# A change to a kernel

A Trainium2 kernel in raw Bass. Each change is traced through the code before it is run; then its result is given, and at the end why.

## The inputs

From the reference program:

~~~python
kernel_name = 'mk_vit_tower_d1_tok_img768_r4_a4e7ed'
~~~

The reference program's inputs, by name, type and shape:

~~~text
x: float32 [16, 3, 64, 64]
L0_tok_W0: float32 [64, 48]
L0_tok_b0: float32 [64]
L0_tok_W1: float32 [64, 192]
L0_tok_b1: float32 [64]
L0_tok_W2: float32 [64, 768]
L0_tok_b2: float32 [64]
L0_tok_Wf: float32 [192, 192]
L0_tok_bf: float32 [192]
L0_tok_idx0: int32 [4096]
L0_tok_idx1: int32 [1024]
L0_tok_idx2: int32 [256]
L0_attn_w_qkv: float32 [192, 576]
L0_attn_w_out: float32 [192, 192]
L0_attn_b_out: float32 [192]
L0_attn_ln_g: float32 [192]
L0_attn_ln_b: float32 [192]
L0_ffn_Wr: float32 [16, 192]
L0_ffn_W1: float32 [16, 192, 768]
L0_ffn_b1: float32 [16, 768]
L0_ffn_W2: float32 [16, 768, 192]
L0_ffn_b2: float32 [16, 192]
~~~

## The kernel

This version passes the check below. Parts that the changes do not touch are left out, as marked.

~~~python
import concourse.bass as bass
# ... lines 2 to 9 stand in the diff
    B, T, E = out.shape
    TT = T // P
    NT = B * TT
    GP = 16
    C0, C1, C2 = (a.shape[1] // B for a in (x0, x1, x2))
    T1, T2 = idx1.shape[0] // GP, idx2.shape[0] // GP
    EM = w0t.shape[1]
# ... lines 17 to 23 stand in the diff
    TOPK = 2
    NTILE = TOPK * NT + NE - 1
    ROW = E + 2
    ID, GATE = E, E + 1
    EPS = 1e-5
# ... lines 29 to 34 stand in the diff
        def sb(name, shape, dt=fp32):
            return ctx.enter_context(nc.sbuf_tensor(name, shape, dt))
        def ps(name, shape):
            return ctx.enter_context(nc.psum_tensor(name, shape, fp32))
# ... lines 39 to 61 stand in the diff
        lng_b = sb("lng_b", [P, E])
# ... lines 63 to 70 stand in the diff
            def part(shape, dt=fp32):
# ... lines 72 to 77 stand in the diff
                if dt != fp32:
                    a = a.bitcast(dt)
                names = "abcd"[:len(shape) - 1]
                if len(shape) == 2:
                    return a
# ... lines 83 to 98 stand in the diff
        st1 = sb("st1", [P, TT, 6])
        mv1 = sb("mv1", [P, TT, 2])
        rs1 = sb("rs1", [P, TT])
# ... lines 102 to 113 stand in the diff
        onT = sb("onT", [KH, 2 * T])
# ... lines 115 to 132 left out
        iota = sb("iota", [P, NTILE])
# ... lines 134 to 164 left out
        BK = ps("BK", [P, 8, 512])
        S, ST, M0, M1 = BK[:, 0:HU, :], BK[:, HU:2 * HU, :], BK[:, 6, :], BK[:, 7, :]
        H = [BK[:, 2 * p:2 * p + 2, :].rearrange("p b n -> p (b n)")[:, 0:FF] for p in range(2)]
# ... lines 168 to 195 stand in the diff
        def moe_loads(sp):
            sp.wait_ge(s["r_tab"], 1)
            sp.wait_ge(s["sc2"], 16 * NT)
            sp.wait_ge(s["sc1"], 16 * NT)
# ... lines 200 to 288 left out
        def moe_vector(dve):
            done = [0]
# ... lines 291 to 378 left out
        def moe_gpsimd(pool):
# ... lines 380 to 382 left out
            pool.wait_ge(s["pool_r"], B)
# ... lines 384 to 386 left out
            pool.wait_ge(s["r_gate2"], 1)
# ... lines 388 to 394 stand in the diff
                pool.wait_ge(s["m_y"], t + 1)
                pool.wait_ge(s[f"m_meta{p}"], 16 * k + 16)
                wait_prev(pool, s["m_add"], 16 * t)
                nc.gpsimd.tensor_tensor(yg8[p][:, :], ysum[p][:, :], meta[p][:, 1:2].to_broadcast([P, E]),
                                        ALU.mult).then_inc(s["m_yg"], 1)
# ... lines 400 to 410 left out
            with pool.Fori(1, NTILE // 2) as k:
                add(2 * k, k, 0)
                add(2 * k + 1, k, 1)
            add(NTILE - 1, NTILE // 2, 0, more=False)
# ... lines 415 to 430 stand in the diff
                (lnb_b[:, :], ln_b.partition_broadcast(P)),
            ]
# ... lines 433 to 466 stand in the diff
                last.then_inc(s["pe_xT"], 1)
# ... lines 468 to 474 stand in the diff
                    last = nc.tensor.matmul(M0[0:T2, EM:2 * EM], x12T[:, at + c * T2:at + (c + 1) * T2],
# ... lines 476 to 486 stand in the diff
                for c in range(TT):
                    o = M0[:, c * E:(c + 1) * E]
                    nc.tensor.matmul(o, y01[:, c * P:(c + 1) * P], wfa[:, :], start=True, stop=False)
                    last = nc.tensor.matmul(o, y2[:, c * P:(c + 1) * P], wfb[:, :], start=False, stop=True)
                last.then_inc(s["pe_h"], 1)
            def f_x1T(n):
                pe.wait_ge(s["dve_x1"], n + 1)
                for c in range(2):
                    for t in range(TT):
# ... lines 496 to 552 stand in the diff
                    pe.wait_ge(s["dve_v"], i + 1)
                pe.wait_ge(s["act_exp"], U * i + u + 1)
# ... lines 555 to 560 left out
            def b_oT(j, t):
                if t == 0:
                    pe.wait_ge(s["act_oT"], U * j + U)
                else:
                    pe.wait_ge(s["dve_on"], TT * j + t)
                for u in range(U):
                    last = transpose(M1[:, u * HU * 32:(u + 1) * HU * 32], oT[:, u, t * P:(t + 1) * P], HU * 32)
                last.then_inc(s["pe_oT"], 1)
            def b_onT(j):
                pe.wait_ge(s["dve_on"], TT * j + TT)
                for c in range(2):
                    for t in range(TT):
                        f = on[:, t, :, :].rearrange("p h d -> p (h d)")
                        last = transpose(M1[0:KH, (c * TT + t) * P:(c * TT + t + 1) * P],
                                         f[:, c * KH:(c + 1) * KH], P)
                last.then_inc(s["pe_onT"], 1)
            def b_y(j):
# ... lines 578 to 584 left out
            def b_x2T(j):
                pe.wait_ge(s["dve_x2"], j + 1)
                for c in range(2):
                    for t in range(TT):
                        last = transpose(M1[0:KH, (c * TT + t) * P:(c * TT + t + 1) * P],
                                         x2c[:, t, c * KH:(c + 1) * KH], P)
                last.then_inc(s["pe_x2T"], 1)
            def b_lg(j):
                pe.wait_ge(s["act_x2T"], j + 1)
# ... lines 594 to 597 left out
                                                start=(c == 0), stop=(c == 1))
# ... lines 599 to 676 stand in the diff
        def _(act):
            act.wait_ge(s["ld_const"], n_const)
# ... lines 679 to 690 stand in the diff
                wait_prev(act, s["pe_h"], n)
                nc.scalar.activation(y01[:, :], M0[:, 0:T], ACT.Identity, bias=bias01[:, :])
                nc.scalar.activation(y2[0:EM, :], M0[0:EM, T:2 * T], ACT.Identity, bias=bias2[:, :]) \
                    .then_inc(s["act_y"], 1)
            def f_x1T(n):
                act.wait_ge(s["pe_x1T"], n + 1)
# ... lines 697 to 714 stand in the diff
                nc.scalar.activation(pT[u % 2][:, :, :], ST[:, :, :], ACT.Exp).then_inc(s["act_exp"], 1)
            def a_oT(i, u):
                act.wait_ge(s["pe_pv"], U * i + u + 1)
                if u == 0:
                    wait_prev(act, s["pe_oT"], TT * i)
                nc.scalar.activation(oT[:, u, :], M1[0:HU * 32, 0:T], ACT.Copy).then_inc(s["act_oT"], 1)
            def b_onT(j):
                act.wait_ge(s["pe_onT"], j + 1)
                wait_prev(act, s["pe_yat"], j)
                nc.scalar.activation(onT[:, :], M1[0:KH, :], ACT.Copy).then_inc(s["act_onT"], 1)
            def b_x2T(j):
                act.wait_ge(s["pe_x2T"], j + 1)
                wait_prev(act, s["pe_lg"], j)
                nc.scalar.activation(x2T[:, :], M1[0:KH, :], ACT.Copy).then_inc(s["act_x2T"], 1)
            def step(i, p, tok, att, clo):
# ... lines 730 to 774 stand in the diff
                last.then_inc(done_st, 1)
                apart(dve)
# ... lines 777 to 785 left out
            def f_h(n):
                dve.wait_ge(s["pe_h"], n + 1)
                dst = hr[:, ds(TT * n, TT), :]
# ... lines 789 to 791 left out
                dve.wait_ge(s["dve_h"], n + 1)
# ... lines 793 to 795 left out
            def f_x1(n):
                dve.wait_ge(s["pool_rs1"], n + 1)
# ... lines 798 to 808 stand in the diff
                nc.vector.tensor_copy(v[p][:, :, :, 0:HD],
                                      M0[:, 0:TT * E].rearrange("p (t h d) -> p t h d", t=TT, d=HD)) \
# ... lines 811 to 827 stand in the diff
                    wait_prev(dve, s["pe_onT"], j)
                m = M1[:, 0:HEADS * 32].rearrange("p (h d) -> p h d", d=32)
                nc.vector.reciprocal(rden[:, t, :], m[:, :, HD]).then_inc(s["dve_rden"], 1)
                dve.wait_ge(s["dve_rden"], TT * j + t + 1)
# ... lines 832 to 834 left out
            def b_yb(j):
# ... lines 836 to 858 left out
            def b_lg(j):
                dve.wait_ge(s["pe_lg"], j + 1)
                nc.vector.tensor_copy(lg[:, ds(TT * j, TT), :], M1[:, 0:TT * NE].rearrange("p (t e) -> p t e", e=NE)) \
# ... lines 862 to 899 stand in the diff
        def _(pool):
# ... lines 901 to 905 left out
                .then_inc(s["pool_init"], 1)
# ... lines 907 to 915 stand in the diff
                                             bass.IndirectOffsetOnAxis(i1[:, g:g + 1], 0)).then_inc(s["ga1"], 16)
            pool.wait_ge(s["ld_idx0"], 16)
            for c in range(TT):
                for g in range(GP):
# ... lines 920 to 930 stand in the diff
                    .then_inc(s["pool_xs"], 1)
            def rsqrt(rs, mv, var, ready, free, added, done, n):
                pool.wait_ge(ready, n + 1)
                wait_prev(pool, free, n)
# ... lines 935 to 944 stand in the diff
                    rsqrt(rs1, mv1, var1, s["dve_mv1"], s["dve_x1"], s["pool_var1"], s["pool_rs1"], n)
                if clo:
                    hj = hr[:, ds(TT * j, TT), :]
                    pool.wait_ge(s["dve_yn"], j + 1)
                    nc.gpsimd.tensor_tensor(yg[:, :, :], yn[:, :, :], lng_b[:, :].unsqueeze(1).to_broadcast([P, TT, E]),
                                            ALU.mult).then_inc(s["pool_ln"], 1)
                    pool.wait_ge(s["pool_ln"], 2 * j + 1)
                    nc.gpsimd.tensor_tensor(yl[:, :, :], yg[:, :, :], lnb_b[:, :].unsqueeze(1).to_broadcast([P, TT, E]),
# ... lines 953 to 960 stand in the diff
            over_images(pool, step)
# ... lines 962 to 973 left out
def kernel(**inputs):
# ... lines 975 to 980 left out
    B, C, H, _ = x.shape
    T, P = 256, 128
# ... lines 983 to 987 left out
    arrays = {
# ... lines 989 to 995 left out
        "ew1": a["L0_ffn_W1"], "eb1": a["L0_ffn_b1"], "ew2": a["L0_ffn_W2"], "eb2": a["L0_ffn_b2"],
# ... lines 997 to 1003 stand in the diff
    nc = bacc.Bacc("TRN2", target_bir_lowering=False, num_devices=1)
# ... lines 1005 to 1010 left out
~~~

## The check

Each version is built for the chip and then run in the instruction-level simulator with its race detector on. The run must end, and the outputs must be finite and agree with the reference within bounds. A version can fail by a data race, a semaphore race, a deadlock, NaN or inf, wrong values, a read of memory that it has not written, or a refusal by the build. The simulator fills memory that was never written with NaN and refuses most reads of bytes that still belong to an earlier tile.

## Change 1, to the kernel above

~~~diff
--- before.py
+++ after.py
@@ -2,8 +2,8 @@
 from concourse import mybir
 from contextlib import ExitStack
 def vit_tower(nc, x0, x1, x2, w0t, w1t, w2t, b012, wft, bf, idx0, idx1, idx2, w_qkv, w_out, b_out, ln_g, ln_b,
-              wrt, ew1, eb1, ew2, eb2, c_ident, c_tri, c_interp1, c_interp2, c_kone, c_iota, out):
-    fp32, i32 = mybir.dt.float32, mybir.dt.int32
+              wrt, ew1, eb1, ew2, eb2, c_ident, c_tri, c_interp1, c_interp2, c_iota, out):
+    fp32, bf16, i32 = mybir.dt.float32, mybir.dt.bfloat16, mybir.dt.int32
     ALU, ACT, AX = mybir.AluOpType, mybir.ActivationFunctionType, mybir.AxisListType
     ds = bass.ds
     P = 128
@@ -17,7 +17,11 @@
     KH = E // 2
     HD, HEADS = 16, E // 16
     U, HU = 4, HEADS // 4
-    G = HEADS // 4
+    HH = HEADS // 2
+    NPART = 3
+    QPART, KPART = (0, 0, 1, 1, 0, 2), (0, 1, 0, 1, 2, 0)
+    KS = len(QPART) * HD
+    KM = KS + NPART
     NX1, NX2 = GP * C1 // KH, GP * C2 // KH
     NE, DM, FF = ew1.shape
     FC = FF // P
@@ -29,6 +33,8 @@
     SCALE = 1.0 / HD ** 0.5
     HILO = 512 // P
     xs_d = nc.dram_tensor("slot_rows", (NTILE * P, ROW), fp32).ap()
+    g2_d = nc.dram_tensor("level2_patches", (idx2.shape[0], x2.shape[1]), fp32).ap()
+    qk_d = nc.dram_tensor("qk_parts", (2, 2, NPART, E, T), bf16).ap()
     acc_d = nc.dram_tensor("acc_rows", (NT * P + P, E), fp32).ap()
     ctx = ExitStack()
     with ctx:
@@ -39,23 +45,22 @@
         def sem(name):
             return ctx.enter_context(nc.semaphore(name))
         ident = sb("ident", [P, P])
+        ident16 = sb("ident16", [P, P], bf16)
         tri = sb("tri", [P, P])
         ones = sb("ones", [P, P])
-        kone = sb("kone", [P, 1])
         mhalf = sb("mhalf", [P, TT])
         epsc = sb("epsc", [P, TT])
-        m1c = sb("m1c", [T1, T])
-        m2c = sb("m2c", [T2, T])
-        w0s = sb("w0s", [GP * C0, EM])
+        bd = sb("bd", [P, P])
+        rr = sb("rr", [P, T])
+        bd2 = sb("bd2", [P, EM])
+        rr2 = sb("rr2", [P, T])
         w1s = sb("w1s", [KH, NX1, EM])
         w2s = sb("w2s", [KH, NX2, EM])
         bias01 = sb("bias01", [P, 1])
         bias2 = sb("bias2", [EM, 1])
         wfa = sb("wfa", [P, E])
         wfb = sb("wfb", [EM + 1, E])
-        wq = sb("wq", [KH, 2, G * P])
-        wk = sb("wk", [KH, 2, G * P])
-        wv = sb("wv", [KH, 2, E])
+        wqkv = sb("wqkv", [KH, 2, 3 * E])
         wo = sb("wo", [KH, 2, E])
         wr = sb("wr", [KH, 2, NE])
         bout_b = sb("bout_b", [P, E])
@@ -63,8 +68,11 @@
         lnb_b = sb("lnb_b", [P, E])
         i0 = sb("i0", [P, TT, GP], i32)
         i1 = sb("i1", [T1, GP], i32)
-        i2 = sb("i2", [T2, GP], i32)
-        n_shared = GP * B * (C2 + C1 + TT * C0)
+        i2 = sb("i2", [P, T2 * GP // P], i32)
+        g1 = sb("g1", [T1, GP, B * C1])
+        g0 = sb("g0", [P, TT, GP, B * C0])
+        g2 = sb("g2", [P, T2 * GP // P, B * C2])
+        n_shared = 17000
         shared = sb("shared", [P, n_shared])
         def carve():
             at = [0]
@@ -72,6 +80,8 @@
                 n = 1
                 for d in shape[1:]:
                     n *= d
+                if dt == bf16:
+                    n //= 2
                 a = shared[0:shape[0], at[0]:at[0] + n]
                 at[0] += n
                 assert at[0] <= n_shared
@@ -83,16 +93,10 @@
                 return a.rearrange(f"p ({' '.join(names)}) -> p {' '.join(names)}",
                                    **dict(zip(names[1:], shape[2:])))
             return part
-        early = carve()
-        g2 = early([T2, GP, B * C2])
-        g1 = early([T1, GP, B * C1])
-        g0 = early([P, TT, GP, B * C0])
         xs0 = sb("xs0", [P, TT, GP, C0])
         xs1 = sb("xs1", [T1, GP, C1])
-        xs2 = sb("xs2", [T2, GP, C2])
-        x0T = sb("x0T", [GP * C0, T])
+        xs2 = [sb(f"xs2{p}", [T2, GP, C2]) for p in range(2)]
         x12T = sb("x12T", [KH, NX1 * T1 + NX2 * T2])
-        o12 = sb("o12", [T1, 2 * EM])
         y01 = sb("y01", [P, T])
         y2 = sb("y2", [EM + 1, T])
         hr = sb("hr", [P, NT, E])
@@ -102,12 +106,17 @@
         var1 = sb("var1", [P, TT])
         xn1 = sb("xn1", [P, TT, E])
         x1T = sb("x1T", [KH, 2, T])
-        qT = [sb(f"qT{p}", [P, G, T]) for p in range(2)]
-        kT = [sb(f"kT{p}", [P, G, T]) for p in range(2)]
+        early = carve()
+        qk = early([KH, 2, NPART, 2, T], bf16)
+        qkr = [early([KH, 2 * T]) for which in range(2)]
+        qs = [early([KM, HEADS, T], bf16) for p in range(2)]
+        ks = [early([KM, HEADS, T], bf16) for p in range(2)]
         v = [sb(f"v{p}", [P, TT, HEADS, 2 * HD]) for p in range(2)]
-        negmax = sb("negmax", [P, TT, HEADS, 32])
-        qa = sb("qa", [P, G, T])
-        pT = [sb(f"pT{p}", [P, HU, 2 * T]) for p in range(2)]
+        negmax = sb("negmax", [P, TT, HEADS])
+        nmr = sb("nmr", [P, 2, TT, HH])
+        nm = sb("nm", [P, 2, TT, NPART, HH], bf16)
+        nmT = sb("nmT", [NPART * HH, 2, T], bf16)
+        pT = [early([P, HU, 2 * T]) for p in range(2)]
         oT = sb("oT", [HU * 32, U, T])
         rden = sb("rden", [P, TT, HEADS])
         on = sb("on", [P, TT, HEADS, HD])
@@ -168,28 +177,35 @@
         XT = [BK[:, 4 + p, :] for p in range(2)]
         Y = [BK[:, 6 + p, 0:E] for p in range(2)]
         names = ("ld_const ld_idx0 ld_idx1 ld_idx2 ga0 ga1 ga2 ld_w dve_init pool_init pool_zero ld_pad pool_xs "
-                 "pe_xT pe_o12 pe_y pe_h pe_x1T pe_q01 pe_q2k0 pe_k12 pe_v pe_s pe_nmT pe_st pe_pv "
-                 "pe_oT pe_onT pe_yat pe_x2T pe_lg act_xT act_o12 act_y act_x1T act_q01 act_q2k0 act_exp "
-                 "act_oT act_onT act_x2T dve_max dve_qa dve_on dve_rden dve_h dve_st1 dve_mv1 dve_x1 dve_k12 dve_v "
+                 "pe_xT pe_o12 pe_y pe_h pe_x1T pe_q pe_k pe_v pe_s pe_nmT pe_st pe_pv "
+                 "pe_oT pe_onT pe_yat pe_x2T pe_lg act_xT act_o12 act_y act_x1T act_q act_k act_nmT act_exp "
+                 "act_oT act_onT act_x2T dve_max dve_nmp dve_nm dve_on dve_rden dve_h dve_st1 dve_mv1 dve_x1 dve_q dve_k dve_q3 dve_k3 pool_q pool_k dve_v "
                  "dve_yb dve_st2 dve_mv2 dve_yn dve_st3 dve_mv3 dve_x2 dve_lg pool_rs1 pool_rs2 pool_rs3 "
-                 "pool_var1 pool_var2 pool_var3 pool_ln pool_h2 pool_r st_acc "
+                 "ld_xs20 ld_xs21 st_g2 st_qk0 st_qk1 ld_qk0 ld_qk1 ld_mx0 ld_mx1 pool_var1 pool_var2 pool_var3 pool_ln pool_h2 pool_r st_acc "
                  "r_dve r_ls r_exp r_cnt pe_rank pe_tot r_slot r_gate1 r_gate2 r_tab sc1 sc2 "
                  "m_x0 m_x1 m_wa0 m_wa1 m_wb0 m_wb1 m_b0 m_b1 m_tr m_xT m_s1 m_gelu m_s2 m_y m_yg m_add m_meta0 m_meta1 out_done").split()
         s = {n: sem(n) for n in names}
-        n_const = 20 * 16
+        N_QK = 16 * 2 * len(QPART)
+        n_const = 16 * 16
         block = ctx.enter_context(nc.Block())
         def over_images(eng, step):
             step(-1, 1, True, False, False)
             step(0, 0, True, True, False)
             step(1, 1, True, True, True)
             step(2, 0, True, True, True)
-            with eng.Fori(1, (B - 2) // 2) as k:
+            with eng.Fori(1, B // 2 - 2) as k:
                 step(2 * k + 1, 1, True, True, True)
                 step(2 * k + 2, 0, True, True, True)
+            step(B - 3, (B - 3) % 2, True, True, True)
+            step(B - 2, (B - 2) % 2, True, True, True)
             step(B - 1, (B - 1) % 2, False, True, True)
             step(B, B % 2, False, False, True)
         def apart(eng):
             eng.wait_ge(s["ld_const"], n_const)
+        def more(n):
+            return not isinstance(n, int) or n + 1 < B
+        def half(i, p):
+            return (i - p) // 2
         def wait_prev(eng, which, count):
             if not (isinstance(count, int) and count <= 0):
                 eng.wait_ge(which, count)
@@ -388,7 +404,7 @@
             for t in range(NT):
                 nc.gpsimd.indirect_dma_start(xs_d, bass.IndirectOffsetOnAxis(slot[1][:, t:t + 1], 0),
                                              xrow[:, t, :], None).then_inc(s["sc2"], 16)
-            pool.wait_ge(s["st_acc"], 16 * B)
+            pool.wait_ge(s["st_acc"], 16)
             def load_meta(t, p):
                 pool.dma_start(meta[p][:, :], xs_d[ds(t * P, P), E:ROW]).then_inc(s[f"m_meta{p}"], 16)
             def add(t, k, p, more=True):
@@ -415,16 +431,15 @@
         @block.sync
         def _(sp):
             sp.dma_start(i0[:, :, :], idx0.rearrange("(c p g) -> p c g", c=TT, g=GP)).then_inc(s["ld_idx0"], 16)
-            sp.dma_start(i2[:, :], idx2.rearrange("(p g) -> p g", g=GP)).then_inc(s["ld_idx2"], 16)
+            sp.dma_start(i2[:, :], idx2.rearrange("(p c) -> p c", p=P)).then_inc(s["ld_idx2"], 16)
             sp.dma_start(i1[:, :], idx1.rearrange("(p g) -> p g", g=GP)).then_inc(s["ld_idx1"], 16)
             consts = [
-                (ident[:, :], c_ident), (tri[:, :], c_tri), (kone[:, :], c_kone), (m1c[:, :], c_interp1),
-                (m2c[:, :], c_interp2), (iota[:, :], c_iota), (w0s[:, :], w0t),
+                (ident[:, :], c_ident), (tri[:, :], c_tri), (iota[:, :], c_iota),
                 (w1s[:, :, :], w1t.rearrange("(c p) e -> p c e", p=KH)),
                 (w2s[:, :, :], w2t.rearrange("(c p) e -> p c e", p=KH)),
                 (bias01[:, :], b012[0:P, :]), (bias2[:, :], b012[P:P + EM, :]),
                 (wfa[:, :], wft[0:P, :]), (wfb[0:EM, :], wft[P:E, :]), (wfb[EM:EM + 1, :], bf),
-                (wv[:, :, :], w_qkv[:, 2 * E:3 * E].rearrange("(c p) n -> p c n", p=KH)),
+                (wqkv[:, :, :], w_qkv.rearrange("(c p) n -> p c n", p=KH)),
                 (wo[:, :, :], w_out.rearrange("(c p) n -> p c n", p=KH)),
                 (wr[:, :, :], wrt.rearrange("(c p) n -> p c n", p=KH)),
                 (bout_b[:, :], b_out.partition_broadcast(P)), (lng_b[:, :], ln_g.partition_broadcast(P)),
@@ -433,34 +448,66 @@
             for dst, src in consts:
                 sp.dma_start(dst, src).then_inc(s["ld_const"], 16)
             sp.wait_ge(s["dve_init"], 1)
-            for dst, at in ((wq, 0), (wk, E)):
-                for c in range(2):
-                    sp.dma_start(dst[:, c, :].rearrange("p (h d) -> p h d", d=32)[:, :, 0:HD],
-                                 w_qkv[c * KH:(c + 1) * KH, at:at + E].rearrange("p (h d) -> p h d", d=HD)) \
-                        .then_inc(s["ld_w"], 16)
+            for dst, src in ((bd[0:GP * C0, 0:EM], w0t), (rr[P - T1:P, :], c_interp1), (rr2[0:T2, :], c_interp2)):
+                sp.dma_start(dst, src).then_inc(s["ld_w"], 16)
             sp.wait_ge(s["pool_init"], 3)
             sp.dma_start(xs_d.rearrange("(t p) n -> p t n", p=P),
                          padrow[:, :].unsqueeze(1).to_broadcast([P, NTILE, ROW])).then_inc(s["ld_pad"], 16)
             sp.dma_start(acc_d[NT * P:NT * P + P, :], padrow[:, 0:E]).then_inc(s["ld_pad"], 16)
-            with sp.Fori(0, B) as j:
-                sp.wait_ge(s["pool_r"], j + 1)
-                sp.dma_start(acc_d[ds(j * T, T), :].rearrange("(t p) e -> p t e", p=P),
-                             hr[:, ds(TT * j, TT), :]).then_inc(s["st_acc"], 16)
+            def a_mx(i, p, v):
+                sp.wait_ge(s["act_nmT"], 2 * i + v + 1)
+                for part in range(NPART):
+                    sp.dma_start(qs[p][KS + part:KS + part + 1, v * HH:(v + 1) * HH, :],
+                                 nmT[part * HH:(part + 1) * HH, v, :]).then_inc(s[f"ld_mx{p}"], 16)
+            def f_qk(n, p, m):
+                apart(sp)
+                sp.wait_ge(s["dve_k3"], n + 1)
+                wait_prev(sp, s["pe_st"], U * (n - 1))
+                sp.dma_start(qk_d[p].rearrange("a b (c r) t -> r a b c t", r=KH), qk[:, :, :, :, :]) \
+                    .then_inc(s[f"st_qk{p}"], 16)
+                sp.wait_ge(s[f"st_qk{p}"], 16 * m + 16)
+                for dst, a, parts in ((qs[p], 0, QPART), (ks[p], 1, KPART)):
+                    for r, b in enumerate(parts):
+                        sp.dma_start(dst[r * HD:(r + 1) * HD, :, :],
+                                     qk_d[p, a, b].rearrange("(h d) t -> d h t", d=HD)) \
+                            .then_inc(s[f"ld_qk{p}"], 16)
+            def f_xs2(n, p):
+                wait_prev(sp, s["pe_xT"], n - 1)
+                sp.dma_start(xs2[p][:, :, :], g2_d.rearrange("(t g) (b c) -> b t g c", g=GP, c=C2)[ds(n, 1)]
+                             .rearrange("a t g c -> (a t) g c")).then_inc(s[f"ld_xs2{p}"], 16)
+            def step(i, p, tok, att, clo):
+                if tok and more(i + 1):
+                    f_xs2(i + 2, p)
+                if att:
+                    a_mx(i, p, 0)
+                    a_mx(i, p, 1)
+                if tok:
+                    f_qk(i + 1, 1 - p, half(i + 1, 1 - p))
+            sp.wait_ge(s["ga2"], 16 * (T2 * GP // P))
+            sp.dma_start(g2_d.rearrange("(p c) n -> p c n", p=P), g2[:, :, :]).then_inc(s["st_g2"], 16)
+            sp.wait_ge(s["st_g2"], 16)
+            f_xs2(0, 0)
+            over_images(sp, step)
+            sp.wait_ge(s["pool_r"], B)
+            sp.dma_start(acc_d[0:NT * P, :].rearrange("(t p) e -> p t e", p=P), hr[:, :, :]).then_inc(s["st_acc"], 16)
             moe_loads(sp)
         @block.tensor
         def _(pe):
             pe.wait_ge(s["ld_const"], n_const)
-            pe.wait_ge(s["ld_w"], 64)
-            pe.wait_ge(s["dve_init"], 2)
+            pe.wait_ge(s["ld_w"], 48)
+            pe.wait_ge(s["dve_init"], 3)
             def transpose(dst, src, n):
                 return nc.tensor.matmul(dst, src, ident[0:n, 0:n], start=True, stop=True, is_transpose=True)
-            def f_xT(n):
+            def f_xT(n, p):
+                if isinstance(n, int) and n == 0:
+                    pe.wait_ge(s["pool_xs"], 1)
+                    pe.wait_ge(s["ld_xs20"], 16)
                 for c in range(TT):
                     transpose(M0[0:GP * C0, c * P:(c + 1) * P], xs0[:, c, :, :].rearrange("p g c -> p (g c)"), P)
                 f = xs1[:, :, :].rearrange("p g c -> p (g c)")
                 for c in range(NX1):
                     transpose(M0[0:KH, T + c * T1:T + (c + 1) * T1], f[:, c * KH:(c + 1) * KH], T1)
-                f = xs2[:, :, :].rearrange("p g c -> p (g c)")
+                f = xs2[p][:, :, :].rearrange("p g c -> p (g c)")
                 at = T + NX1 * T1
                 for c in range(NX2):
                     last = transpose(M0[0:KH, at + c * T2:at + (c + 1) * T2], f[:, c * KH:(c + 1) * KH], T2)
@@ -468,7 +515,7 @@
             def f_o12(n):
                 pe.wait_ge(s["act_xT"], n + 1)
                 for c in range(NX1):
-                    nc.tensor.matmul(M0[0:T1, 0:EM], x12T[:, c * T1:(c + 1) * T1], w1s[:, c, :],
+                    nc.tensor.matmul(M0[P - T1:P, 0:EM], x12T[:, c * T1:(c + 1) * T1], w1s[:, c, :],
                                      start=(c == 0), stop=(c == NX1 - 1))
                 at = NX1 * T1
                 for c in range(NX2):
@@ -476,11 +523,9 @@
                                             w2s[:, c, :], start=(c == 0), stop=(c == NX2 - 1))
                 last.then_inc(s["pe_o12"], 1)
             def f_y(n):
-                apart(pe)
                 pe.wait_ge(s["act_o12"], n + 1)
-                nc.tensor.matmul(M0[0:EM, 0:T], w0s[:, :], x0T[:, :], start=True, stop=True)
-                nc.tensor.matmul(M0[EM:2 * EM, 0:T], o12[:, 0:EM], m1c[:, :], start=True, stop=True)
-                nc.tensor.matmul(M0[0:EM, T:2 * T], o12[0:T2, EM:2 * EM], m2c[:, :], start=True, stop=True) \
+                nc.tensor.matmul(M0[:, 0:T], bd[:, :], rr[:, :], start=True, stop=True)
+                nc.tensor.matmul(M0[0:EM, T:2 * T], bd2[:, :], rr2[:, :], start=True, stop=True) \
                     .then_inc(s["pe_y"], 1)
             def f_h(n):
                 pe.wait_ge(s["act_y"], n + 1)
@@ -496,57 +541,47 @@
                         last = transpose(M0[0:KH, (c * TT + t) * P:(c * TT + t + 1) * P],
                                          xn1[:, t, c * KH:(c + 1) * KH], P)
                 last.then_inc(s["pe_x1T"], 1)
-            def project(dst, w, g):
-                for c in range(2):
-                    last = nc.tensor.matmul(dst, w[:, c, g * P:(g + 1) * P], x1T[:, c, :],
-                                            start=(c == 0), stop=(c == 1))
-                return last
-            def f_q01(n):
-                pe.wait_ge(s["act_x1T"], n + 1)
-                project(M0[:, 0:T], wq, 0)
-                project(M0[:, T:2 * T], wq, 1).then_inc(s["pe_q01"], 1)
-            def f_q2k0(n):
-                pe.wait_ge(s["act_q01"], n + 1)
-                project(M0[:, 0:T], wq, 2)
-                project(M0[:, T:2 * T], wk, 0).then_inc(s["pe_q2k0"], 1)
-            def f_k12(n):
-                pe.wait_ge(s["act_q2k0"], n + 1)
-                project(M0[:, 0:T], wk, 1)
-                project(M0[:, T:2 * T], wk, 2).then_inc(s["pe_k12"], 1)
+            def f_qk(n, which, free, done):
+                pe.wait_ge(free, n + 1)
+                for h in range(2):
+                    at = which * E + h * KH
+                    for c in range(2):
+                        last = nc.tensor.matmul(M0[0:KH, h * T:(h + 1) * T], wqkv[:, c, at:at + KH], x1T[:, c, :],
+                                                start=(c == 0), stop=(c == 1))
+                last.then_inc(done, 1)
             def f_v(n):
-                pe.wait_ge(s["dve_k12"], n + 1)
+                pe.wait_ge(s["dve_k"], n + 1)
                 for t in range(TT):
                     for c in range(2):
                         last = nc.tensor.matmul(M0[:, t * E:(t + 1) * E], x1T[:, c, t * P:(t + 1) * P],
-                                                wv[:, c, :], start=(c == 0), stop=(c == 1))
+                                                wqkv[:, c, 2 * E:3 * E], start=(c == 0), stop=(c == 1))
                 last.then_inc(s["pe_v"], 1)
             def a_s(i, p, u):
                 if u == 0:
-                    pe.wait_ge(s["act_q2k0"], i + 1)
-                    pe.wait_ge(s["dve_k12"], i + 1)
+                    pe.wait_ge(s[f"ld_qk{p}"], N_QK * half(i, p) + N_QK)
                 wait_prev(pe, s["dve_max"], U * i + u)
                 for t in range(TT):
                     for a in range(HU):
-                        g, r = divmod(HU * u + a, 4)
-                        rows = slice(32 * r, 32 * r + 32)
-                        last = nc.tensor.matmul(S[:, a, t * T:(t + 1) * T], qT[p][rows, g, t * P:(t + 1) * P],
-                                                kT[p][rows, g, :], start=True, stop=True)
+                        h = HU * u + a
+                        last = nc.tensor.matmul(S[:, a, t * T:(t + 1) * T], qs[p][0:KS, h, t * P:(t + 1) * P],
+                                                ks[p][0:KS, h, :], start=True, stop=True)
                 last.then_inc(s["pe_s"], 1)
-            def a_nmT(i, g):
-                pe.wait_ge(s["dve_max"], U * i + g + 2)
+            def a_nmT(i, v):
+                pe.wait_ge(s["dve_nm"], 2 * i + v + 1)
                 for t in range(TT):
-                    last = transpose(M1[:, t * P:(t + 1) * P],
-                                     negmax[:, t, 4 * g:4 * g + 4, :].rearrange("p h d -> p (h d)"), P)
+                    last = nc.tensor.matmul(M1[0:NPART * HH, t * P:(t + 1) * P],
+                                            nm[:, v, t, :, :].rearrange("p a h -> p (a h)"), ident16[:, :],
+                                            start=True, stop=True)
                 last.then_inc(s["pe_nmT"], 1)
             def a_st(i, p, u):
-                pe.wait_ge(s["dve_qa"], G * i + min(u + 1, G))
+                if u % 2 == 0:
+                    pe.wait_ge(s[f"ld_mx{p}"], 16 * NPART * (2 * half(i, p) + u // 2 + 1))
                 wait_prev(pe, s["act_exp"], U * i + u)
                 for t in range(TT):
                     for a in range(HU):
-                        g, r = divmod(HU * u + a, 4)
-                        rows = slice(32 * r, 32 * r + 32)
-                        last = nc.tensor.matmul(ST[:, a, t * T:(t + 1) * T], kT[p][rows, g, t * P:(t + 1) * P],
-                                                qa[rows, g, :], start=True, stop=True)
+                        h = HU * u + a
+                        last = nc.tensor.matmul(ST[:, a, t * T:(t + 1) * T], ks[p][:, h, t * P:(t + 1) * P],
+                                                qs[p][:, h, :], start=True, stop=True)
                 last.then_inc(s["pe_st"], 1)
             def a_pv(i, p, u):
                 if u == 0:
@@ -599,78 +634,75 @@
                 last.then_inc(s["pe_lg"], 1)
             def step(i, p, tok, att, clo):
                 n, j = i + 1, i - 1
+                if tok:
+                    f_xT(n, 1 - p)
+                if clo:
+                    b_oT(j, 0)
                 if att:
                     a_s(i, p, 0)
                 if clo:
-                    b_oT(j, 0)
+                    b_oT(j, 1)
+                if tok:
+                    f_o12(n)
                 if att:
                     a_s(i, p, 1)
                 if clo:
-                    b_oT(j, 1)
+                    b_onT(j)
+                if tok:
+                    f_y(n)
                 if att:
                     if clo:
-                        pe.wait_ge(s["dve_on"], TT * j + TT)
-                    if tok:
-                        pe.wait_ge(s["dve_v"], n)
-                        pe.wait_ge(s["pool_xs"], n + 1)
+                        pe.wait_ge(s["act_onT"], j + 1)
                     a_nmT(i, 0)
-                if tok:
-                    if not att:
-                        pe.wait_ge(s["pool_xs"], n + 1)
-                    f_xT(n)
+                    a_s(i, p, 2)
+                if tok:
+                    f_h(n)
+                if clo:
+                    if att:
+                        pe.wait_ge(s["act_nmT"], 2 * i + 1)
+                    b_y(j)
+                if att:
+                    a_s(i, p, 3)
+                    pe.wait_ge(s["dve_yb"], j + 1) if clo else pe.wait_ge(s["act_nmT"], 2 * i + 1)
+                    a_nmT(i, 1)
+                if tok:
+                    f_x1T(n)
                 if att:
                     a_st(i, p, 0)
-                    a_s(i, p, 2)
-                if tok:
-                    f_o12(n)
+                if tok:
+                    f_qk(n, 0, s["act_x1T"], s["pe_q"])
+                if att:
+                    pe.wait_ge(s["act_nmT"], 2 * i + 2)
+                    a_pv(i, p, 0)
+                    a_st(i, p, 1)
+                if tok:
+                    f_qk(n, 1, s["dve_q"], s["pe_k"])
+                if att:
+                    pe.wait_ge(s["act_oT"], U * i + 1)
+                    a_pv(i, p, 1)
+                    a_st(i, p, 2)
+                if clo:
+                    pe.wait_ge(s["act_oT"], U * i + 2) if att else pe.wait_ge(s["dve_yb"], j + 1)
+                    b_x2T(j)
+                if att:
+                    pe.wait_ge(s["act_x2T"], j + 1) if clo else pe.wait_ge(s["act_oT"], U * i + 2)
+                    a_pv(i, p, 2)
+                    a_st(i, p, 3)
+                if tok:
+                    if more(n):
+                        pe.wait_ge(s[f"ld_xs2{p}"], 16 * half(n + 1, p) + 16)
+                    f_v(n)
                 if clo:
                     if att:
-                        pe.wait_ge(s["dve_qa"], G * i + 1)
-                    b_onT(j)
-                if att:
-                    pe.wait_ge(s["act_onT"], j + 1) if clo else pe.wait_ge(s["dve_qa"], G * i + 1)
-                    a_nmT(i, 1)
-                    a_st(i, p, 1)
-                if tok:
-                    f_y(n)
-                if att:
-                    pe.wait_ge(s["dve_qa"], G * i + 2)
-                    a_pv(i, p, 0)
-                    a_s(i, p, 3)
-                if clo:
-                    if att:
-                        pe.wait_ge(s["act_oT"], U * i + 1)
-                    b_y(j)
-                if tok:
-                    f_h(n)
-                if att:
-                    pe.wait_ge(s["dve_yb"], j + 1) if clo else pe.wait_ge(s["act_oT"], U * i + 1)
-                    a_nmT(i, 2)
-                    a_st(i, p, 2)
-                    pe.wait_ge(s["dve_qa"], G * i + 3)
-                    a_pv(i, p, 1)
-                    a_st(i, p, 3)
-                if tok:
-                    f_x1T(n)
-                if att:
-                    pe.wait_ge(s["act_oT"], U * i + 2)
-                    a_pv(i, p, 2)
-                if tok:
-                    f_q01(n)
-                    f_q2k0(n)
-                if att:
-                    pe.wait_ge(s["act_oT"], U * i + 3)
+                        pe.wait_ge(s["act_oT"], U * i + 3)
+                    b_lg(j)
+                if att:
+                    pe.wait_ge(s["dve_lg"], j + 1) if clo else pe.wait_ge(s["act_oT"], U * i + 3)
                     a_pv(i, p, 3)
                 if tok:
-                    f_k12(n)
-                if clo:
-                    pe.wait_ge(s["act_oT"], U * i + 4) if att else pe.wait_ge(s["dve_yb"], j + 1)
-                    b_x2T(j)
-                    b_lg(j)
-                if tok:
-                    f_v(n)
-                if clo and att:
-                    pe.wait_ge(s["dve_lg"], j + 1)
+                    pe.wait_ge(s["dve_v"], n + 1)
+                    if more(n):
+                        pe.wait_ge(s["pool_xs"], n + 2)
             over_images(pe, step)
             moe_tensor(pe)
         @block.scalar
@@ -679,12 +711,12 @@
             def f_xT(n):
                 act.wait_ge(s["pe_xT"], n + 1)
                 wait_prev(act, s["pe_y"], n)
-                nc.scalar.activation(x0T[:, :], M0[0:GP * C0, 0:T], ACT.Copy)
+                nc.scalar.activation(rr[0:GP * C0, :], M0[0:GP * C0, 0:T], ACT.Copy)
                 nc.scalar.activation(x12T[:, :], M0[0:KH, T:2 * T], ACT.Copy).then_inc(s["act_xT"], 1)
             def f_o12(n):
                 act.wait_ge(s["pe_o12"], n + 1)
-                nc.scalar.activation(o12[:, 0:EM], M0[0:T1, 0:EM], ACT.Copy)
-                nc.scalar.activation(o12[0:T2, EM:2 * EM], M0[0:T2, EM:2 * EM], ACT.Copy) \
+                nc.scalar.activation(bd[P - T1:P, EM:2 * EM], M0[P - T1:P, 0:EM], ACT.Copy)
+                nc.scalar.activation(bd2[0:T2, :], M0[0:T2, EM:2 * EM], ACT.Copy) \
                     .then_inc(s["act_o12"], 1)
             def f_y(n):
                 act.wait_ge(s["pe_y"], n + 1)
@@ -697,18 +729,15 @@
                 wait_prev(act, s["pe_v"], n)
                 nc.scalar.activation(x1T[:, :, :].rearrange("p c t -> p (c t)"), M0[0:KH, :], ACT.Copy) \
                     .then_inc(s["act_x1T"], 1)
-            def f_q01(n, p):
-                act.wait_ge(s["pe_q01"], n + 1)
-                wait_prev(act, s["pe_s"], U * (n - 1))
-                wait_prev(act, s["pe_st"], U * (n - 1))
-                wait_prev(act, s["dve_qa"], G * (n - 1))
-                nc.scalar.activation(qT[p][:, 0:2, :].rearrange("p g t -> p (g t)"), M0[:, :], ACT.Copy,
-                                     scale=SCALE).then_inc(s["act_q01"], 1)
-            def f_q2k0(n, p):
-                act.wait_ge(s["pe_q2k0"], n + 1)
-                nc.scalar.activation(qT[p][:, 2, :], M0[:, 0:T], ACT.Copy, scale=SCALE)
-                nc.scalar.activation(kT[p][:, 0, :], M0[:, T:2 * T], ACT.Identity, bias=kone[:, :]) \
-                    .then_inc(s["act_q2k0"], 1)
+            def f_qk(n, p, which, scale, ready, done):
+                act.wait_ge(ready, n + 1)
+                if which == 0:
+                    wait_prev(act, s[f"st_qk{1 - p}"], 16 * half(n + 1, 1 - p))
+                nc.scalar.activation(qk[:, which, 0, :, :].rearrange("p h t -> p (h t)"), M0[0:KH, :], ACT.Copy,
+                                     scale=scale).then_inc(done, 1)
+            def a_nmT(i, v):
+                act.wait_ge(s["pe_nmT"], 2 * i + v + 1)
+                nc.scalar.activation(nmT[:, v, :], M1[0:NPART * HH, 0:T], ACT.Copy).then_inc(s["act_nmT"], 1)
             def a_exp(i, u):
                 act.wait_ge(s["pe_st"], U * i + u + 1)
                 wait_prev(act, s["pe_pv"], U * i + u - 1)
@@ -730,45 +759,49 @@
                 n, j = i + 1, i - 1
                 if tok:
                     f_xT(n)
+                    f_o12(n)
+                if clo:
+                    b_onT(j)
+                if tok:
+                    f_y(n)
+                if att:
+                    a_nmT(i, 0)
+                    a_nmT(i, 1)
+                if tok:
+                    f_x1T(n)
                 if att:
                     a_exp(i, 0)
                 if tok:
-                    f_o12(n)
-                if clo:
-                    b_onT(j)
-                if att:
+                    f_qk(n, 1 - p, 0, SCALE, s["pe_q"], s["act_q"])
+                if att:
+                    a_oT(i, 0)
                     a_exp(i, 1)
                 if tok:
-                    f_y(n)
-                if att:
-                    a_oT(i, 0)
+                    f_qk(n, 1 - p, 1, 1.0, s["pe_k"], s["act_k"])
+                if att:
+                    a_oT(i, 1)
                     a_exp(i, 2)
-                    a_oT(i, 1)
+                if clo:
+                    b_x2T(j)
+                if att:
+                    a_oT(i, 2)
                     a_exp(i, 3)
-                if tok:
-                    f_x1T(n)
-                if att:
-                    a_oT(i, 2)
-                if tok:
-                    f_q01(n, 1 - p)
-                    f_q2k0(n, 1 - p)
-                if att:
                     a_oT(i, 3)
-                if clo:
-                    b_x2T(j)
             over_images(act, step)
             moe_scalar(act)
         @block.vector
         def _(dve):
-            nc.vector.memset(wq[:, :, :], 0.0)
-            nc.vector.memset(wk[:, :, :], 0.0).then_inc(s["dve_init"], 1)
+            for a in (bd, rr, bd2):
+                nc.vector.memset(a[:, :], 0.0)
+            nc.vector.memset(rr2[:, :], 0.0).then_inc(s["dve_init"], 1)
             for p in range(2):
                 nc.vector.memset(v[p][:, :, :, :], 1.0)
-            nc.vector.memset(negmax[:, :, :, :], 0.0)
+                nc.vector.memset(ks[p][KS:KM, :, :], 1.0)
             nc.vector.memset(ones[:, :], 1.0)
             nc.vector.memset(y2[EM:EM + 1, :], 1.0).then_inc(s["dve_init"], 1)
             dve.wait_ge(s["dve_init"], 2)
             dve.wait_ge(s["ld_const"], n_const)
+            nc.vector.tensor_copy(ident16[:, :], ident[:, :]).then_inc(s["dve_init"], 1)
             def norm_stats(src, st, mv, done_st, done_mv, n):
                 for t in range(TT):
                     last = nc.vector.bn_stats(st[:, t, :], src(t))
@@ -798,11 +831,16 @@
                 wait_prev(dve, s["pe_x1T"], n)
                 normalize(lambda t: xn1[:, t, :], lambda t: hr[:, ds(TT * n + t, 1), :].rearrange("p a e -> p (a e)"),
                           mv1, rs1).then_inc(s["dve_x1"], 1)
-            def f_k12(n, p):
-                dve.wait_ge(s["pe_k12"], n + 1)
-                wait_prev(dve, s["pe_st"], U * (n - 1))
-                nc.vector.tensor_scalar(kT[p][:, 1:3, :].rearrange("p g t -> p (g t)"), M0[:, :], kone[:, :],
-                                        None, ALU.add).then_inc(s["dve_k12"], 1)
+            def f_qk(n, which, scale, ready, done):
+                dve.wait_ge(ready, n + 1)
+                nc.vector.scalar_tensor_tensor(qkr[which][:, :], M0[0:KH, :], scale,
+                                               qk[:, which, 0, :, :].rearrange("p h t -> p (h t)"),
+                                               ALU.mult, ALU.subtract).then_inc(done, 1)
+            def f_qk3(n, which, ready, done):
+                dve.wait_ge(ready, n + 1)
+                nc.vector.tensor_tensor(qk[:, which, 2, :, :].rearrange("p h t -> p (h t)"), qkr[which][:, :],
+                                        qk[:, which, 1, :, :].rearrange("p h t -> p (h t)"),
+                                        ALU.subtract).then_inc(done, 1)
             def f_v(n, p):
                 dve.wait_ge(s["pe_v"], n + 1)
                 wait_prev(dve, s["pe_pv"], U * (n - 1))
@@ -811,17 +849,21 @@
                     .then_inc(s["dve_v"], 1)
             def a_max(i, u):
                 dve.wait_ge(s["pe_s"], U * i + u + 1)
-                if u == 0:
-                    wait_prev(dve, s["pe_nmT"], G * i)
-                nc.vector.tensor_reduce(negmax[:, :, HU * u:HU * u + HU, HD].rearrange("p t h -> p h t"),
+                nc.vector.tensor_reduce(negmax[:, :, HU * u:HU * u + HU].rearrange("p t h -> p h t"),
                                         S[:, :, :].rearrange("p a (t k) -> p a t k", t=TT), AX.X, ALU.max,
                                         negate=True).then_inc(s["dve_max"], 1)
-            def a_qa(i, p, g):
-                dve.wait_ge(s["pe_nmT"], G * i + g + 1)
-                if g == 0:
-                    wait_prev(dve, s["pe_st"], U * i)
-                nc.vector.tensor_tensor(qa[:, g, :], M1[:, 0:T], qT[p][:, g, :], ALU.add) \
-                    .then_inc(s["dve_qa"], 1)
+            def a_nm(i, v):
+                dve.wait_ge(s["dve_max"], U * i + 2 * v + 2)
+                wait_prev(dve, s["pe_nmT"], 2 * i)
+                m, at = negmax[:, :, v * HH:(v + 1) * HH], NPART * (2 * i + v)
+                nc.vector.tensor_copy(nm[:, v, :, 0, :], m).then_inc(s["dve_nmp"], 1)
+                dve.wait_ge(s["dve_nmp"], at + 1)
+                nc.vector.tensor_tensor(nmr[:, v, :, :], m, nm[:, v, :, 0, :], ALU.subtract).then_inc(s["dve_nmp"], 1)
+                dve.wait_ge(s["dve_nmp"], at + 2)
+                nc.vector.tensor_copy(nm[:, v, :, 1, :], nmr[:, v, :, :]).then_inc(s["dve_nmp"], 1)
+                dve.wait_ge(s["dve_nmp"], at + 3)
+                nc.vector.tensor_tensor(nm[:, v, :, 2, :], nmr[:, v, :, :], nm[:, v, :, 1, :], ALU.subtract) \
+                    .then_inc(s["dve_nm"], 1)
             def b_on(j, t):
                 dve.wait_ge(s["pe_oT"], TT * j + t + 1)
                 if t == 0:
@@ -862,38 +904,41 @@
                     .then_inc(s["dve_lg"], 1)
             def step(i, p, tok, att, clo):
                 n, j = i + 1, i - 1
+                if clo:
+                    b_on(j, 0)
                 if att:
                     a_max(i, 0)
                 if clo:
-                    b_on(j, 0)
+                    b_on(j, 1)
                 if att:
                     a_max(i, 1)
-                if clo:
-                    b_on(j, 1)
-                if att:
-                    a_qa(i, p, 0)
+                    a_nm(i, 0)
                     a_max(i, 2)
-                    a_qa(i, p, 1)
+                if tok:
+                    f_h(n)
+                if clo:
+                    b_yb(j)
+                if att:
                     a_max(i, 3)
-                if clo:
-                    b_yb(j)
-                if tok:
-                    f_h(n)
-                if att:
-                    a_qa(i, p, 2)
+                    a_nm(i, 1)
+                if tok:
+                    f_x1(n)
                 if clo:
                     b_yn(j)
                 if tok:
-                    f_x1(n)
+                    f_qk(n, 0, SCALE, s["act_q"], s["dve_q"])
                 if clo:
                     b_stats(j)
                 if tok:
-                    f_k12(n, 1 - p)
+                    f_qk3(n, 0, s["pool_q"], s["dve_q3"])
+                    f_qk(n, 1, 1.0, s["act_k"], s["dve_k"])
                 if clo:
                     b_x2(j)
+                if tok:
+                    f_qk3(n, 1, s["pool_k"], s["dve_k3"])
+                    f_v(n, 1 - p)
+                if clo:
                     b_lg(j)
-                if tok:
-                    f_v(n, 1 - p)
             over_images(dve, step)
             moe_vector(dve)
         @block.gpsimd
@@ -907,9 +952,9 @@
             nc.gpsimd.iota(xrow[:, :, ID].bitcast(i32), [[P, NT]], base=0, channel_multiplier=1) \
                 .then_inc(s["pool_init"], 1)
             pool.wait_ge(s["ld_idx2"], 16)
-            for g in range(GP):
-                nc.gpsimd.indirect_dma_start(g2[:, g, :], None, x2,
-                                             bass.IndirectOffsetOnAxis(i2[:, g:g + 1], 0)).then_inc(s["ga2"], 16)
+            for c in range(T2 * GP // P):
+                nc.gpsimd.indirect_dma_start(g2[:, c, :], None, x2,
+                                             bass.IndirectOffsetOnAxis(i2[:, c:c + 1], 0)).then_inc(s["ga2"], 16)
             pool.wait_ge(s["ld_idx1"], 16)
             for g in range(GP):
                 nc.gpsimd.indirect_dma_start(g1[:, g, :], None, x1,
@@ -920,11 +965,10 @@
                     nc.gpsimd.indirect_dma_start(g0[:, c, g, :], None, x0,
                                                  bass.IndirectOffsetOnAxis(i0[:, c, g:g + 1], 0)) \
                         .then_inc(s["ga0"], 16)
-            for k, n in (("ga2", GP), ("ga1", GP), ("ga0", TT * GP)):
+            for k, n in (("ga1", GP), ("ga0", TT * GP)):
                 pool.wait_ge(s[k], 16 * n)
             def f_xs(n):
                 wait_prev(pool, s["pe_xT"], n)
-                nc.gpsimd.tensor_copy(xs2[:, :, :], g2[:, :, ds(n * C2, C2)])
                 nc.gpsimd.tensor_copy(xs1[:, :, :], g1[:, :, ds(n * C1, C1)])
                 nc.gpsimd.tensor_copy(xs0[:, :, :, :].rearrange("p t g c -> p (t g) c"),
                                       g0[:, :, :, ds(n * C0, C0)].rearrange("p t g c -> p (t g) c")) \
@@ -935,10 +979,17 @@
                 nc.gpsimd.tensor_tensor(var[:, :], mv[:, :, 1], epsc[:, :], ALU.add).then_inc(added, 1)
                 pool.wait_ge(added, n + 1)
                 nc.gpsimd.tensor_tensor(rs[:, :], var[:, :], mhalf[:, :], ALU.pow).then_inc(done, 1)
+            def f_qk2(n, which, ready, done):
+                apart(pool)
+                pool.wait_ge(ready, n + 1)
+                nc.gpsimd.tensor_copy(qk[:, which, 1, :, :].rearrange("p h t -> p (h t)"), qkr[which][:, :]) \
+                    .then_inc(done, 1)
             def step(i, p, tok, att, clo):
                 n, j = i + 1, i - 1
-                if tok:
-                    f_xs(n)
+                if isinstance(n, int) and n == 0:
+                    f_xs(0)
+                if tok and more(n):
+                    f_xs(n + 1)
                 if clo:
                     rsqrt(rs2, mv2, var2, s["dve_mv2"], s["dve_yn"], s["pool_var2"], s["pool_rs2"], j)
                 if tok:
@@ -953,8 +1004,15 @@
                                             ALU.add).then_inc(s["pool_ln"], 1)
                     pool.wait_ge(s["pool_ln"], 2 * j + 2)
                     nc.gpsimd.tensor_tensor(hj, hj, yl[:, :, :], ALU.add).then_inc(s["pool_h2"], 1)
+                    apart(pool)
                     pool.wait_ge(s["pool_h2"], j + 1)
+                if tok:
+                    f_qk2(n, 0, s["dve_q"], s["pool_q"])
+                if clo:
                     rsqrt(rs3, mv3, var3, s["dve_mv3"], s["dve_x2"], s["pool_var3"], s["pool_rs3"], j)
+                if tok:
+                    f_qk2(n, 1, s["dve_k"], s["pool_k"])
+                if clo:
                     pool.wait_ge(s["dve_x2"], j + 1)
                     nc.gpsimd.tensor_copy(xrow[:, ds(TT * j, TT), 0:E], x2c[:, :, :])
                     nc.gpsimd.tensor_tensor(hj, hj, x2c[:, :, :], ALU.add).then_inc(s["pool_r"], 1)
@@ -997,7 +1055,6 @@
         "c_ident": np.eye(P, dtype=np.float32), "c_tri": np.triu(np.ones((P, P), np.float32), 1),
         "c_interp1": _interpolation(a[k + "idx1"].size // 16, T),
         "c_interp2": _interpolation(a[k + "idx2"].size // 16, T),
-        "c_kone": (np.arange(P) % 32 == 16).astype(np.float32)[:, None],
         "c_iota": np.tile(np.arange(2 * B * T // P + 15, dtype=np.float32), (P, 1)),
     }
     arrays = {n: np.ascontiguousarray(v) for n, v in arrays.items()}
~~~

### Trace

1. Hunks in order.
 - Signature, constants: `c_kone` goes; `bf16`, `HH`, `NPART=3`, `KS`, `KM` arrive.
 - DRAM scratch `g2_d`, `qk_d`.
 - SBUF: `bd/rr/bd2/rr2`, `wqkv` and `ident16` replace `w0s/m1c/m2c/o12/x0T/wq/wk/wv`; `g0/g1/g2` leave `shared`; `qk/qkr/qs/ks/pT` enter it.
 - Semaphores: `ld_qk*`, `st_qk*`, `ld_mx*`, `ld_xs2*`, `dve_nm*` and others; `n_const` is 16*16.
 - `over_images` peels step B-3 and B-2; `more` and `half` are added.
 - SP: constant loads, q/k round trip through DRAM, `a_mx`, `f_xs2`, one final `st_acc`.
 - PE, ACT, DVE, Pool: block-diagonal token matmuls, bf16 three-part q/k, max folded in as three extra contraction rows, new step orders on M0 and M1.

2. Constants. The list now holds 3 + 2 + 2 + 3 + 1 + 1 + 1 + 3 = 16 entries, equal to `n_const/16`. `ld_w` has 3 loads, and PE waits for 48. `dve_init` has increments on the rr2 memset, on y2 and on the ident16 copy, and PE waits for 3. Counts agree.

3. Token matmuls. E=192 follows from KH and P+EM, with EM=64. `x12T` is copied from 256 columns, which fits T1=64 and T2=16. Does a part of `bd` stay unwritten? All of `bd`, `rr`, `bd2`, `rr2` are zeroed before `ld_w` loads are issued (`sp.wait_ge(s["dve_init"], 1)`). ACT writes `bd[64:128, 64:128]` and `rr[0:GP*C0]`; the off-diagonal blocks stay zero. ACT reuse is held by `wait_prev(act, s["pe_y"], n)`. M0[64:128,0:64] and M0[0:16,64:128] sit in different quadrants, so their start flags cannot clear each other's bits under the Trainium skill's PSUM page. Closed.

4. Space. `early` takes 1536 for qk, 1024 for qkr, 4*1536 for qs/ks and 3072 for pT: 11776 words of 17000. The removed `qT/kT/qa/pT/negmax`, `wq/wk/wv` and token buffers are larger than what is added outside if B is 16. The late carve's lines are left out, but its old limit was 1056*B under the same sizes.

5. xs2 path. Image 0 goes to slot 0; step -1 loads image 1 into slot 1; step 0 loads image 2 into slot 0 after `pe_xT>=1`. PE waits `16*half(n+1,p)+16`: at i=-1 that is 16 on `ld_xs21`, at i=0 it is 32 on `ld_xs20`. The last load is image B-1 at step B-3; at step B-2 `more(B-1)` is false. Each slot has its own semaphore, and the next load waits for PE's use of the earlier one. Closed.

6. q/k parts. Part 0 is ACT's bf16 copy, `qkr` is scale*q minus part 0, Pool copies part 1, DVE subtracts part 2. DVE rereads `qkr` only after `pool_q`, itself after `dve_q`. ACT overwrites part 0 for image n after `st_qk{1-p}>=16*half(n+1,1-p)`: n=1 gives 16 on `st_qk0`, the store of image 0. The six QPART/KPART pairs give 96 rows, and memset ones fill ks rows 96:99. Values look sound.

7. qk loads. Each image puts 12 DMAs of 16 on `ld_qk{p}`, and PE waits `N_QK*half+N_QK`, N_QK=192: the whole batch. The next batch on that parity follows `pe_st>=U*(n-1)`, hence PE's wait. No partial total is awaited. `st_qk{p}` has one DMA at a time. Closed.

8. Max rows. SP runs `a_mx(i, p, 0)` then `a_mx(i, p, 1)`. Each waits only for `act_nmT >= 2*i+v+1` and issues three DMAs, all `.then_inc(s[f"ld_mx{p}"], 16)`. PE waits, in `a_st` with u=0, for `16*NPART*(2*half(i,p)+0+1)`: for image 0 it is 48, while both calls together give 96. Can the v=1 increments come before that wait is met?
 PE's order is `a_nmT(i,0)`, `a_s` 2 and 3, `a_nmT(i,1)`, then `a_st(i,p,0)`. `a_nmT(i,1)` waits for `dve_nm` and either `dve_yb` or `act_nmT`; none depends on `ld_mx`. ACT's `a_nmT(i,1)` needs `pe_nmT` only. So `act_nmT` can reach 2 with the v=0 DMAs still in flight, and SP, which never waits on `ld_mx`, issues three more onto the same semaphore.

9. Is the order of one issuing queue enough to close this? The Trainium skill's DMA page says completion is not FIFO per issuing engine, and that two DMAs in flight on one semaphore let a wait pass before the earlier has landed. With `[1, 6, 256]` against `[6, 256]` the DMAs share engines at most in part by that page's rule, and no printed line orders them. So 48 can be made of increments from either v, and PE may read qs rows 96:99 of heads 0..5 before their bytes land. For i=1 the same holds on `ld_mx1`, for i=2 at 144 of 192, and so on to B-1. The u=2 wait for 96 is a full total and is safe.

10. Remaining places. `nm`, `nmr` have `dve_nmp` waits at 3*(2i+v)+1..3, matching three increments per call. `nmT` for image i+1 is rewritten by ACT after `pe_nmT`, which on PE stands behind `a_st(i)` waits for all of `ld_mx`; closed. M1 users alternate behind `act_nmT`, `act_onT`, `dve_on`, `dve_yb`, `act_oT`, `act_x2T` and `dve_lg`. SP's `f_qk(i+1)` waits for `pe_st>=U*i`, already due, and Pool places `f_qk2` around rs3 in the order DVE needs, so no cycle shows. `st_acc` is one DMA awaited at 16.

11. Weighing. The arithmetic, counts and slot reuse hold. The one fault is structural and present for every image: an intermediate wait on `ld_mx{p}` that the second half's increments can also meet. A detector of semaphore races is expected to name it at image 0, before any value goes wrong. The doubt left is whether it treats one queue's DMAs as ordered. Forecast: a semaphore race.

Verdict before the run: it fails with a semaphore race (chance of passing: 18 in 100).

### Result

The version failed with a semaphore race.

~~~text
SemaphoreRace: SP (I-106) increments semaphore 175:ld_mx0 from 48 to 64 and is not ordered after PE (I-660)'s wait for it >= 48, which can be met by SP (I-102) (incremented it to 16), SP (I-103) (incremented it to 32), SP (I-104) (incremented it to 48) and also by SP (I-103) (incremented it to 32), SP (I-104) (incremented it to 48) and this update: on hardware the wait may pass after either.
~~~

## Trying a fix

Steps 8 and 9 found this: I-660 is the `u == 0` wait for 48 on `ld_mx0`, and the increment from 48 to 64 belongs to `v = 1`. Each half needs its own semaphore; indexing the existing pair by `v` needs no new name and keeps both halves in flight.

~~~diff
--- before.py
+++ after.py
@@ -459,5 +459,5 @@
                 for part in range(NPART):
                     sp.dma_start(qs[p][KS + part:KS + part + 1, v * HH:(v + 1) * HH, :],
-                                 nmT[part * HH:(part + 1) * HH, v, :]).then_inc(s[f"ld_mx{p}"], 16)
+                                 nmT[part * HH:(part + 1) * HH, v, :]).then_inc(s[f"ld_mx{v}"], 16)
             def f_qk(n, p, m):
                 apart(sp)
@@ -576,5 +576,5 @@
             def a_st(i, p, u):
                 if u % 2 == 0:
-                    pe.wait_ge(s[f"ld_mx{p}"], 16 * NPART * (2 * half(i, p) + u // 2 + 1))
+                    pe.wait_ge(s[f"ld_mx{u // 2}"], 16 * NPART * (i + 1))
                 wait_prev(pe, s["act_exp"], U * i + u)
                 for t in range(TT):
~~~

Each image now adds exactly 48 to each semaphore, and PE awaits the full total. The next image's DMAs follow `act_nmT`, hence `pe_nmT`, which PE reaches only after both waits of the present image, so no uncounted increment can overtake one. The remaining risk is a fault hidden behind the stop at image 0, such as an alias between the changed `early` region and left-out late tiles. The printed orders show no cycle, so a pass is likelier. Chance of passing: 77 in 100.

The patched version passed the check.

The pass confirms that this separation of the halves removes the race and that the printed orders and space hold in simulation; the patched version was not run on a chip. It cures the fault and gives up nothing of the change: both halves stay in flight. "Each half needs its own semaphore" is too strong: an SP wait for the first half's full total between the two calls would also order them, at the cost of that overlap.

## Why change 1 failed

An increment that a wait did not count is safe when it is ordered after the wait, or after the increments that the wait counted. The second half's DMAs were ordered after neither. Before the change no DMA stood here: DVE added the maxima from M1 into `qa`, and PE waited for `dve_qa`, which one engine raised in its own order.

A chip could be harmed (not run). The Trainium skill's DMA page says completion is not FIFO per issuing engine. By its rule for k, six source rows against six heads likely give k=6, so each DMA adds 10 at once: six issued DMAs can give 60 before any data lands.

The trace in hindsight. Step 8 decided it, with 48 of 96 and an SP that "never waits on `ld_mx`"; step 9 supplied the chip rule. Step 9 has a false aside: "share engines at most in part by that page's rule". With six heads on the destination side and six rows on the source side each DMA likely gets k=6, and HWDGE takes the lowest-numbered k, so all six DMAs would use the same six engines. The race stands, since the page lets the other 10 increments of each DMA arrive at once. The result settles step 11's doubt: being issued from one queue did not order these DMAs' increments. Step 4 rested on left-out lines and an assumed B of 16; the patched version's pass bears out its space total. Step 10's "no cycle shows" was untested by the failing run, and the patched version ran to the end.

To carry over. When a change puts two batches of DMAs on one semaphore and waits for the first batch's total, check that the second batch is issued only after that wait, or after the first batch's full total; being on the same issuing queue does not order their increments.
